# A change to a kernel

A Trainium2 kernel in raw Bass for eight cores. Each change is traced through the code before it is run; then its result is given, and at the end why.

## The inputs

From the reference program:

~~~python
kernel_name = 'mk_seq_preln_d1_jaxref_2048_9282ac'
def setup_inputs(seed: int = 0):
    np.random.seed(seed)
    _w = jnp.asarray
    def _L0_attn_setup():
        import jax, jax.numpy as jnp
        import numpy as np
        HIDDEN = 2048
        NUM_HEADS = 16
        HEAD_DIM = HIDDEN // NUM_HEADS
        key = jax.random.key(seed)
        ks = jax.random.split(key, 5)
        B, S, H = (2, 2048, HIDDEN)
        qkv_bound = float(np.sqrt(6.0 / (H + 3 * H)))
        out_bound = float(np.sqrt(6.0 / (H + H)))
        return {'x': jax.random.normal(ks[0], (B, S, H), dtype=jnp.float32), 'W_qkv': jax.random.uniform(ks[1], (3 * H, H), minval=-qkv_bound, maxval=qkv_bound, dtype=jnp.float32), 'b_qkv': jnp.zeros((3 * H,), dtype=jnp.float32), 'W_out': jax.random.uniform(ks[2], (H, H), minval=-out_bound, maxval=out_bound, dtype=jnp.float32), 'b_out': jnp.zeros((H,), dtype=jnp.float32)}
    _L0_attn_in = _L0_attn_setup()
    def _L0_ffn_setup():
        import jax, jax.numpy as jnp
        import numpy as np
        H = 2048
        M = 512
        E = 8
        TOP_K = 2
        N_SHARED = 2
        MS = M * N_SHARED
        B, S = (2, 1024)
        key = jax.random.key(seed)
        ks = jax.random.split(key, 9)
        sc = 0.02
        return {'hidden_states': jax.random.normal(ks[0], (B, S, H), dtype=jnp.float32), 'gate_w': jax.random.normal(ks[1], (E, H), dtype=jnp.float32) * sc, 'Wg': jax.random.normal(ks[2], (E, H, M), dtype=jnp.float32) * sc, 'Wu': jax.random.normal(ks[3], (E, H, M), dtype=jnp.float32) * sc, 'Wd': jax.random.normal(ks[4], (E, M, H), dtype=jnp.float32) * sc, 'sWg': jax.random.normal(ks[5], (H, MS), dtype=jnp.float32) * sc, 'sWu': jax.random.normal(ks[6], (H, MS), dtype=jnp.float32) * sc, 'sWd': jax.random.normal(ks[7], (MS, H), dtype=jnp.float32) * sc}
    _L0_ffn_in = _L0_ffn_setup()
    _d = {
        "L0_attn_x": _L0_attn_in["x"],
        "L0_attn_W_qkv": _L0_attn_in["W_qkv"],
        "L0_attn_b_qkv": _L0_attn_in["b_qkv"],
        "L0_attn_W_out": _L0_attn_in["W_out"],
        "L0_attn_b_out": _L0_attn_in["b_out"],
        "L0_ffn_gate_w": _L0_ffn_in["gate_w"],
        "L0_ffn_Wg": _L0_ffn_in["Wg"],
        "L0_ffn_Wu": _L0_ffn_in["Wu"],
        "L0_ffn_Wd": _L0_ffn_in["Wd"],
        "L0_ffn_sWg": _L0_ffn_in["sWg"],
        "L0_ffn_sWu": _L0_ffn_in["sWu"],
        "L0_ffn_sWd": _L0_ffn_in["sWd"],
    }
    _x0 = _d["L0_attn_x"]
    _d["L0_attn_x"] = jax.random.normal(jax.random.fold_in(jax.random.key(seed), 1), (4, 4096, 2048), dtype=_x0.dtype)
    del _x0
    return _d
~~~

## The kernel

This version passes the check below. Parts that the changes do not touch are left out, as marked.

~~~python
import contextlib
import math
import numpy as np
import concourse.bass as bass
import concourse.mybir as mybir
from concourse.bass_utils import run_bass_kernel_spmd
F32 = mybir.dt.float32
U32 = mybir.dt.uint32
I32 = mybir.dt.int32
BF16 = mybir.dt.bfloat16
AF = mybir.ActivationFunctionType
ALU = mybir.AluOpType
AX = mybir.AxisListType
H = 2048
NH = 16
HD = 128
IC = 16
NEXP = 8
M = 512
MS = 1024
NQ = 4
NB = 39
NSLOT = 128 * (NB + 1)
SCL = 1.0 / math.sqrt(HD)
def build_nc(S=4096):
    OWN = S // 2
    nQT = OWN // 128
# ... lines 28 to 31 left out
    def dram(n, shp, dt, kind):
        return nc.dram_tensor(n, shp, dt, kind=kind).ap()
# ... lines 34 to 51 left out
    hT_s = dram("hT_s", [nQT, 128, H], BF16, "Internal")
    td_s = dram("td_s", [nQT, 128, MS], BF16, "Internal")
# ... lines 54 to 57 left out
    with contextlib.ExitStack() as top:
        def alloc(stack):
            return lambda n, shp, dt: stack.enter_context(nc.sbuf_tensor(n, shp, dt))
        def palloc(stack):
            return lambda n, cols, dt=F32: stack.enter_context(nc.psum_tensor(n, [128, cols], dt))
        def sem(n):
            return top.enter_context(nc.semaphore(n))
        def sems(n, k):
            return [sem(f"{n}{j}") for j in range(k)]
# ... lines 67 to 77 left out
            psC = ps("psC", 512)
            psD = ps("psD", 512)
# ... lines 80 to 85 left out
        sb = alloc(top)
# ... lines 87 to 91 left out
        ident_bf = sb("ident_bf", [128, 128], BF16)
        maskt_bf = sb("maskt_bf", [128, 256], BF16)
        SCOLS = 19968
# ... lines 95 to 122 left out
        with contextlib.ExitStack() as pf:
# ... lines 124 to 141 left out
            d_sb = sb("d_sb", [128, 16], F32)
            e_sb = sb("e_sb", [128, 16], F32)
# ... lines 144 to 157 left out
                bnb_6 = [sb(f"bnb6_{k}", [128, 24], F32) for k in range(2)]
            with contextlib.ExitStack() as p7:
                sb = alloc(p7)
                with contextlib.ExitStack() as pw:
                    wd_7 = [[alloc(pw)(f"wd7_{k}_{i}", [128, NEXP * 512], BF16) for i in range(8)] for k in range(2)]
                w_7 = [[sb(f"w7_{k}_{i}", [128, NEXP * 256], BF16) for i in range(IC)] for k in range(2)]
                hg_7 = [sb(f"hg7_{k}", [128, H], BF16) for k in range(3)]
                hb_7 = [sb(f"hb7_{k}", [128, H], BF16) for k in range(2)]
                sil_7 = [sb(f"sil7_{k}", [128, 512], F32) for k in range(2)]
                td_7 = [sb(f"td7_{k}", [128, 128], BF16) for k in range(2)]
                cum = [sb(f"cum{k}", [128, 384], F32) for k in range(2)]
                with contextlib.ExitStack() as pt:
                    tdT = alloc(pt)("tdT", [128, NQ * NB * 128], BF16)
                with contextlib.ExitStack() as pt:
                    sb = alloc(pt)
                    hT_7 = [sb(f"hT7_{k}", [128, H], BF16) for k in range(3)]
                    tds_7 = [sb(f"tds7_{k}", [128, MS], BF16) for k in range(2)]
                    tdsT_7 = [sb(f"tdsT7_{k}", [128, MS], BF16) for k in range(2)]
                    big = [sb(f"big{k}", [128, 1280], F32) for k in range(2)]
            with contextlib.ExitStack() as p7:
                sb = alloc(p7)
                swd_sb = [sb(f"swd_sb{k}", [128, 8192], BF16) for k in range(2)]
                ht_8 = [sb(f"ht8_{k}", [128, H], F32) for k in range(3)]
                tds_8 = [sb(f"tds8_{k}", [128, MS], BF16) for k in range(2)]
                sb("gap8", [128, 2048], BF16)
                y_8 = [[sb(f"y8_{k}{j}", [128, H], F32) for j in range(2)] for k in range(3)]
                sb("gap9", [128, 8192], BF16)
                ys_8 = [sb(f"ys8_{k}", [128, 1024], F32) for k in range(4)]
        const_ld = sem("const_ld")
        ident_ld = sem("ident_ld")
        const_v = sem("const_v")
        x_ld = sems("x_ld", 2)
        ln_bn = sem("ln_bn")
# ... lines 191 to 217 left out
        o_mm = sem("o_mm")
# ... lines 219 to 222 left out
        ht_ev = sem("ht_ev")
        hT_st = sems("hT_st", 2)
        lg_mm = sem("lg_mm")
        lg_v = sem("lg_v")
        rt_v = sem("rt_v")
        rt_x = sem("rt_x")
        rt_mm = sem("rt_mm")
        rt_s = sem("rt_s")
# ... lines 231 to 235 left out
        hT_ld = sems("hT_ld", 3)
        sg_mm = sem("sg_mm")
        sg_s = sem("sg_s")
        sg_v = sem("sg_v")
        st_tp = sem("st_tp")
        st_ev = sem("st_ev")
        td_st = sems("td_st", 2)
# ... lines 243 to 248 left out
        sil_s = sem("sil_s")
        td_v = sem("td_v")
# ... lines 251 to 264 left out
        def tile_width(g, kt):
            return 512 if kt < 8 * g else 512 - 128 * ((kt - 8 * g) % 4)
# ... lines 267 to 288 left out
        LAG = 38
# ... lines 290 to 322 left out
        def projection_order(h):
            for c in range(nC):
                kinds = "vkq" if c % 2 == 0 else "vk"
                for kind in kinds:
                    for part in range(4):
                        yield ("pj", h, c, kind, part), 0.92
                    if kind == "k":
                        yield ("vturn", h, c), 0.35
                yield ("xl", 8 * h + c + 2), 0.0
# ... lines 332 to 371 left out
        def chunk_last(gc):
            h, c = divmod(gc, nC)
            return pj_no[(h, c, "q" if c % 2 == 0 else "k")]
        def head_last_tile(h):
            return unit_tiles[4 * h + 3][-1]
        def projections_done(E):
            E.wait_ge(pj_mm, len(pj_no))
            E.wait_ge(pj_ev, len(pj_no))
        def attention_done(E):
            projections_done(E)
            E.wait_ge(vt_mm, NH * nC)
            E.wait_ge(vt_ev, NH * nC)
            E.wait_ge(st_mm, len(st_no))
            E.wait_ge(st_v, len(st_no))
            E.wait_ge(ex_s, len(batches))
            E.wait_ge(av_mm, len(tiles))
            E.wait_ge(nm_v, 2 * len(units))
            E.wait_ge(sum_g, len(tiles))
            for k in range(2):
                E.wait_ge(at_st[k], 16 * len(units) // 2)
        def outproj_done(E):
            E.wait_ge(o_mm, 4 * nQT)
            E.wait_ge(o_ev, 4 * nQT)
            E.wait_ge(ln_xn, nTT + nQT)
            E.wait_ge(lg_mm, nQT)
            E.wait_ge(lg_v, 3 * nQT)
            for j in range(3):
                E.wait_ge(h_st[j], 16 * len(range(j, nQT, 3)))
            for j in range(2):
                E.wait_ge(hn_st[j], 16 * nQT // 2)
                E.wait_ge(hT_st[j], 16 * nQT // 2)
        def shared_done(E):
            E.wait_ge(sg_mm, 4 * nQT)
            E.wait_ge(sg_s, 2 * nQT)
            E.wait_ge(sg_v, 2 * nQT)
            E.wait_ge(st_ev, nQT)
            for j in range(2):
                E.wait_ge(td_st[j], 16 * nQT // 2)
        def rows_done(E):
            for j in range(4):
                E.wait_ge(y_st[j], 16 * len(range(j, 2 * NB, 4)))
        NG = NQ * NB
        block = top.enter_context(nc.Block())
        def store_h(E, qt):
            E.wait_ge(o_ev, 4 * (qt + 1))
            E.dma_start(out=h_s[qt], in_=xt_6[qt % 3][:]).then_inc(h_st[qt % 3], 16)
            E.wait_ge(ln_xn, nTT + qt + 1)
            E.dma_start(out=hn_s[qt * 128:(qt + 1) * 128, :], in_=hn_6[qt % 2][:]).then_inc(hn_st[qt % 2], 16)
        def store_hT(E, qt):
            E.wait_ge(ht_ev, 2 * (qt + 1))
            E.dma_start(out=hT_s[qt], in_=hT_6[qt % 2][:]).then_inc(hT_st[qt % 2], 16)
        @block.sync
        def _(E):
            E.dma_start(out=bqkv_sb[:], in_=bqkv_pc).then_inc(const_ld, 16)
            def store_chunk(c):
                E.wait_ge(ta_ev, 8 * (c + 1))
                E.dma_start(out=xn_s[c], in_=xn_c[c % 2][:]).then_inc(xn_st[c % 2], 16)
# ... lines 429 to 435 left out
            def load_chunk(gc):
                E.wait_ge(pj_mm, chunk_last(gc - 2) + 1)
                if gc - 2 < nC:
                    E.wait_ge(xn_st[gc % 2], 16 * ((gc - 2) // 2 + 1))
                E.wait_ge(xn_st[gc % 2], 16 * (gc % nC // 2 + 1))
                E.dma_start(out=xn_c[gc % 2][:], in_=xn_s[gc % nC]).then_inc(xn_ld[gc % 2], 16)
# ... lines 442 to 454 left out
            def load_rows(qt):
                if qt >= 3:
                    E.wait_ge(h_st[qt % 3], 16 * (qt // 3))
                    E.wait_ge(ln_xn, nTT + qt - 2)
                row = 1024 * (qt // 4) + 128 * (qt % 4)
                E.dma_start(out=xt_6[qt % 3][:], in_=x_seq[row:row + 128, :]).then_inc(xr_ld[qt % 3], 16)
            def load_heads(g):
                if g >= 3:
                    E.wait_ge(o_mm, 8 * (g - 2))
                E.dma_start(out=attn_c[g % 3][:].rearrange("p (h s) -> p h s", h=NH),
                            in_=at_s[:, :, g * 256:(g + 1) * 256].rearrange("h p s -> p h s")).then_inc(ac_ld[g % 3], 16)
# ... lines 466 to 475 left out
                if qt + 2 < nQT:
                    load_rows(qt + 2)
                if qt % 2 == 1 and qt // 2 + 3 < nQT // 2:
                    load_heads(qt // 2 + 3)
                if qt >= 1:
                    store_hT(E, qt - 1)
            store_hT(E, nQT - 1)
            outproj_done(E)
            def store_tds(t):
                E.wait_ge(st_ev, t + 1)
                E.dma_start(out=td_s[t], in_=tdsT_7[t % 2][:]).then_inc(td_st[t % 2], 16)
            for t in range(nQT):
                if t >= 3:
                    E.wait_ge(sg_mm, 4 * (t - 2))
                E.dma_start(out=hT_7[t % 3][:], in_=hT_s[t]).then_inc(hT_ld[t % 3], 16)
                if t >= 4:
                    store_tds(t - 4)
                if t == 8:
                    E.wait_ge(list_st, 16 * 32)
                    E.dma_start(out=list_sb[:], in_=list_s.rearrange("(p b) o -> p (b o)", p=128)).then_inc(list_ld, 16)
            for t in range(nQT - 4, nQT):
                store_tds(t)
            for m in range(2 * NB):
                half, b = divmod(m, NB)
                E.wait_ge(y_v, m + 1)
                E.wait_ge(y_s2, m + 1)
                E.dma_start(out=y_s[b * 128:(b + 1) * 128, half * 1024:(half + 1) * 1024],
                            in_=ys_8[m % 4][:]).then_inc(y_st[m % 4], 16)
            def load_last(t):
                if t >= 3:
                    E.wait_ge(o_st, 16 * (t - 2))
                else:
                    E.wait_ge(y_mm, 2 * NB)
                E.dma_start(out=ht_8[t % 3][:], in_=h_s[t]).then_inc(h8_ld[t % 3], 16)
                if t >= 2:
                    E.wait_ge(f_mm, 4 * (t - 1))
                else:
                    E.wait_ge(y_mm, 4 * NB)
                E.dma_start(out=tds_8[t % 2][:], in_=td_s[t]).then_inc(t8_ld[t % 2], 16)
            load_last(0)
            load_last(1)
# ... lines 517 to 524 left out
        def _(E):
            E.dma_start(out=ident_bf[:], in_=ident_in).then_inc(ident_ld, 16)
            E.dma_start(out=maskt_bf[:], in_=maskt_in).then_inc(ident_ld, 16)
            def load_weights(h):
                if h >= 2:
                    E.wait_ge(pj_mm, chunk_last(8 * (h - 2) + 7) + 1)
                for j in range(3):
                    E.dma_start(out=w_sb[3 * (h % 2) + j][:], in_=wqkv_t[16 * j + h]).then_inc(w_ld[h % 2], 16)
# ... lines 533 to 561 left out
            E.dma_start(out=below[:], in_=below_in).then_inc(cst_g, 16)
            E.dma_start(out=bout_bf[:], in_=bout_row).then_inc(cst_g, 16)
            E.memset(zero_sb[:], 0).then_inc(zero_v, 1)
            E.memset(ones_b[:], 1.0).then_inc(zero_v, 1)
            attention_done(E)
            for i in range(4):
                E.dma_start(out=swgu_sb[:, i * 8192:(i + 1) * 8192], in_=swgu[i]).then_inc(swgu_ld, 16)
            def load_quarter(q, i):
                if i == 0 and q >= 2:
                    E.wait_ge(gu_mm, NB * (q - 1))
                if q < NQ:
                    E.dma_start(out=w_7[q % 2][i][:], in_=wgu[q, i]).then_inc(w7_ld[q % 2], 16)
                else:
                    E.dma_start(out=wd_7[q % 2][i][:], in_=wdh[q - NQ, i]).then_inc(w7_ld[q % 2], 16)
            outproj_done(E)
            for i in range(IC):
                load_quarter(0, i)
            E.wait_ge(list_z, 16)
            E.wait_ge(cst_ld, 16 * 2)
            E.wait_ge(rt_v, 24)
            for j in range(32):
                E.indirect_dma_start(out=list_s, out_offset=bass.IndirectOffsetOnAxis(ap=row_u[:, j:j + 1], axis=0),
                                     in_=tokid[:, j % 16:j % 16 + 1], in_offset=None).then_inc(list_st, 16)
            def gather(n):
                if n >= 3:
                    E.wait_ge(hb_mm, 2 * (n - 2))
                b = n % NB
                E.indirect_dma_start(out=hg_7[n % 3][:], out_offset=None, in_=hn_s,
                                     in_offset=bass.IndirectOffsetOnAxis(ap=list_sb[:, b:b + 1], axis=0)
                                     ).then_inc(hg_ld[n % 3], 16)
            E.wait_ge(list_ld, 16)
            for n in range(3):
                gather(n)
            shared_done(E)
            for n in range(3, NG):
                q, b = divmod(n, NB)
                gather(n)
                if 4 <= b < 4 + (16 if q + 1 < NQ else 8):
                    load_quarter(q + 1, b - 4)
            for i in range(8):
                load_quarter(NQ + 1, i)
            E.wait_ge(y_mm, 2 * NB)
            for i in range(2):
                E.dma_start(out=swd_sb[i][:], in_=swd[i]).then_inc(swd_ld, 16)
            E.wait_ge(y_mm, 4 * NB)
            rows_done(E)
            for t in range(nQT):
# ... lines 609 to 615 left out
        def _(E):
            def cols(a, n):
                return [a[:, i * 128:(i + 1) * 128] for i in range(n)]
            E.wait_ge(ident_ld, 32)
            E.wait_ge(const_v, 4)
            def turn_x(t):
                E.wait_ge(ln_xn, t + 1)
                for b in range(2):
                    if 2 * t + b >= 2:
                        E.wait_ge(ta_ev, 2 * t + b - 1)
                    for i in range(8):
                        mm = E.transpose((tb, tb2)[b][:, i * 128:(i + 1) * 128],
                                         xn_a[t % 2][:, (8 * b + i) * 128:(8 * b + i + 1) * 128], ident_bf[:])
                    mm.then_inc(ta_mm, 1)
            def project(h, c, kind, part):
                r = pj_no[(h, c, kind)]
# ... lines 632 to 644 left out
                if part == 3:
                    mm.then_inc(pj_mm, 1)
            def turn_v(h, c):
                n = nC * h + c
                E.wait_ge(pj_ev, pj_no[(h, c, "v")] + 1)
                if n >= 1:
                    E.wait_ge(vt_ev, n)
                else:
                    E.wait_ge(ta_ev, 7)
                if h == 0:
                    E.wait_ge(ta_ev, min(8 * (c + 1) + 7, 8 * nC))
                for i in range(4):
                    mm = E.transpose(tb[:, i * 128:(i + 1) * 128], vt_sb[n % 2][:, i * 128:(i + 1) * 128], ident_bf[:])
                mm.then_inc(vt_mm, 1)
            def project_chunk0(c):
                for kind in ("vkq" if c % 2 == 0 else "vk"):
                    for part in range(4):
                        project(0, c, kind, part)
                turn_v(0, c)
# ... lines 664 to 671 left out
            def ring_free(item):
                if st_no[item] >= 3:
                    E.wait_ge(st_v, st_no[item] - 2)
                elif st_no[item] == 2:
                    E.wait_ge(ta_ev, 8 * nC)
                return sp[st_no[item] % 3]
# ... lines 678 to 724 left out
            attention_done(E)
            def turn_h(qt):
                E.wait_ge(ln_xn, nTT + qt + 1)
                for b in range(2):
                    if qt >= 1:
                        E.wait_ge(ht_ev, 2 * (qt - 1) + b + 1)
                    for i in range(8):
                        mm = E.transpose(psT[b][:, i * 128:(i + 1) * 128],
                                         hn_6[qt % 2][:, (8 * b + i) * 128:(8 * b + i + 1) * 128], ident_bf[:])
                    mm.then_inc(ht_mm, 1)
            def gate_logits(qt):
                E.wait_ge(ht_ev, 2 * (qt + 1))
                if qt >= 1:
                    E.wait_ge(lg_v, 3 * (qt - 1) + 1)
                for i in range(IC):
                    mm = E.matmul(psC[:, 0:8], hT_6[qt % 2][:, i * 128:(i + 1) * 128], gate_bf[:, i * 8:(i + 1) * 8],
                                  start=(i == 0), stop=(i == IC - 1))
                mm.then_inc(lg_mm, 1)
            E.wait_ge(cst_g, 16 * 18)
            for qt in range(nQT):
# ... lines 745 to 747 left out
                for oc in range(4):
# ... lines 749 to 752 left out
                    for i in range(16):
                        if r == 0:
                            E.wait_ge(wout_ld, 16 * 16)
                        mm = E.matmul(ps4[r % 4][:], attn_c[g % 3][:, i * 256 + qt % 2 * 128:i * 256 + qt % 2 * 128 + 128],
                                      wout_sb[:, i * H + oc * 512:i * H + oc * 512 + 512],
                                      start=False, stop=(i == 15))
                    mm.then_inc(o_mm, 1)
                if qt >= 1:
                    turn_h(qt - 1)
                if qt >= 2:
                    gate_logits(qt - 2)
            turn_h(nQT - 1)
            gate_logits(nQT - 2)
            gate_logits(nQT - 1)
            def shared_up(t):
                if t == 0:
                    E.wait_ge(swgu_ld, 16 * 4)
                    E.wait_ge(o_ev, 4 * nQT)
                E.wait_ge(hT_ld[t % 3], 16 * (t // 3 + 1))
                for half in range(2):
                    for what in range(2):
                        if t >= 1 and what == 0:
                            E.wait_ge(sg_s, 2 * (t - 1) + half + 1)
                        if t >= 1 and what == 1:
                            E.wait_ge(sg_v, 2 * (t - 1) + half + 1)
                        for i in range(IC):
                            o = i * 2048 + what * 1024 + half * 512
                            mm = E.matmul(ps4[2 * what + half][:], hT_7[t % 3][:, i * 128:(i + 1) * 128],
                                          swgu_sb[:, o:o + 512], start=(i == 0), stop=(i == IC - 1))
                        mm.then_inc(sg_mm, 1)
            def turn_shared(t):
                E.wait_ge(sg_v, 2 * (t + 1))
                if t >= 2:
                    E.wait_ge(st_ev, t - 1)
                else:
                    E.wait_ge(ht_ev, 2 * nQT)
                for i in range(8):
                    mm = E.transpose(psT[t % 2][:, i * 128:(i + 1) * 128], tds_7[t % 2][:, i * 128:(i + 1) * 128], ident_bf[:])
                mm.then_inc(st_tp, 1)
            for t in range(nQT):
                shared_up(t)
                if t == 0:
                    E.wait_ge(rt_v, 2)
                    E.wait_ge(lg_v, 3 * nQT)
                    E.wait_ge(zero_v, 2)
                    E.matmul(psC[:, 0:256], below[:], oh[:], start=True, stop=True)
                    E.matmul(psC[:, 256:512], ones_b[:], oh[:], start=True, stop=True).then_inc(rt_mm, 1)
                else:
                    turn_shared(t - 1)
            turn_shared(nQT - 1)
            def turn_rows(n):
                E.wait_ge(hg_ld[n % 3], 16 * (n // 3 + 1))
                for b in range(2):
                    if n == 0:
                        E.wait_ge(st_ev, nQT)
                    elif b == 0:
                        E.wait_ge(hb_s, n)
                    else:
                        E.wait_ge(hb_v, n)
                    for i in range(8):
                        mm = E.transpose(psT[b][:, i * 128:(i + 1) * 128],
                                         hg_7[n % 3][:, (8 * b + i) * 128:(8 * b + i + 1) * 128], ident_bf[:])
                    mm.then_inc(hb_mm, 1)
            def gate_up(n):
                q, b = divmod(n, NB)
# ... lines 818 to 821 left out
                if n >= 2:
                    E.wait_ge(td_v, n - 1)
                elif n == 0:
                    E.wait_ge(rt_v, 28)
                at, twice = block_start(b)
                temps = []
                for i in range(IC):
                    mm = E.matmul((psC, psD)[n % 2][:, 0:256], hb_7[n % 2][:, i * 128:(i + 1) * 128],
                                  w_7[q % 2][i][:, bass.ds(at, 256)], start=(i == 0), stop=(i == IC - 1))
                    temps += mm.ins.regs_accessed()[0]
                mm.then_inc(gu_mm, 1)
                release(at, twice, temps)
            def turn_td(n):
                E.wait_ge(td_v, n + 1)
                if n >= 2:
                    E.wait_ge(tt_v, n - 1)
                elif n == 0:
                    E.wait_ge(sg_v, 2 * nQT)
                E.transpose(psU[n % 2][:, 0:128], td_7[n % 2][:], ident_bf[:]).then_inc(tt_mm, 1)
            starts = [E.alloc_register(f"start{k}") for k in range(13)]
            def block_start(b):
                if b % 13 == 0:
                    E.reg_load(starts, base_i[0:1, b:b + 13])
                at = E.snap(starts[b % 13], min_val=0, max_val=256 * (NEXP - 1))
                return at, E.lower_val(at * 2)
            def release(at, twice, temps):
                for name in temps:
                    E.free_register(bass.RegisterHandle(name, twice.engine))
                E.free_register(twice)
                E.free_register(at.val)
# ... lines 852 to 861 left out
            E.wait_ge(tt_v, NG)
            E.wait_ge(td_v, NG)
            for m in range(2 * NB):
                half, b = divmod(m, NB)
# ... lines 866 to 898 left out
        def _(E):
# ... lines 900 to 904 left out
            def norm(n, xa, xn, smt, bnb):
                for i in range(4):
                    E.bn_stats(bnb[:, i * 6:(i + 1) * 6], xa[:, i * 512:(i + 1) * 512]).then_inc(ln_bn, 1)
                E.wait_ge(ln_bn, 4 * (n + 1))
                E.bn_aggr(smt[:, 0:2], bnb[:]).then_inc(ln_mv, 1)
                E.wait_ge(ln_rs, n + 1)
                E.wait_ge(ln_mv, n + 1)
                E.tensor_scalar(xn[:], xa[:], smt[:, 0:1], smt[:, 3:4], ALU.subtract, ALU.mult).then_inc(ln_xn, 1)
# ... lines 913 to 963 left out
            E.wait_ge(cst_ld, 16 * 2)
            def choose(t):
                E.wait_ge(lg_mm, t + 1)
                E.tensor_copy(lgt[:, t * 8:(t + 1) * 8], psC[:, 0:8]).then_inc(lg_v, 1)
                E.wait_ge(lg_v, 3 * t + 1)
                E.max(mx8[:, t * 8:(t + 1) * 8], lgt[:, t * 8:(t + 1) * 8]).then_inc(lg_v, 1)
                E.wait_ge(lg_v, 3 * t + 2)
                E.max_index(ix8[:, t * 8:(t + 1) * 8], mx8[:, t * 8:(t + 1) * 8], lgt[:, t * 8:(t + 1) * 8]).then_inc(lg_v, 1)
            for qt in range(nQT):
                k = qt % 3
                E.wait_ge(xr_ld[k], 16 * (qt // 3 + 1))
                for oc in range(4):
                    r = qt * 4 + oc
                    E.wait_ge(o_mm, r + 1)
                    E.tensor_add(xt_6[k][:, oc * 512:(oc + 1) * 512], ps4[r % 4][:],
                                 xt_6[k][:, oc * 512:(oc + 1) * 512]).then_inc(o_ev, 1)
                E.wait_ge(o_ev, 4 * (qt + 1))
                if qt >= 2:
                    E.wait_ge(hn_st[qt % 2], 16 * (qt // 2))
                    E.wait_ge(ht_mm, 2 * (qt - 1))
                norm(nTT + qt, xt_6[k], hn_6[qt % 2], sm_6[qt % 2], bnb_6[qt % 2])
                if qt >= 3:
                    choose(qt - 3)
            for t in range(nQT - 3, nQT):
                choose(t)
            def shared_product(t):
                for half in range(2):
                    E.wait_ge(sg_mm, 4 * t + 2 * half + 2)
                    E.wait_ge(sg_s, 2 * t + half + 1)
                    if t >= 2:
                        E.wait_ge(st_tp, t - 1)
                    E.tensor_mul(tds_7[t % 2][:, half * 512:(half + 1) * 512], sil_7[half][:], ps4[2 + half][:]).then_inc(sg_v, 1)
            jt = lambda a: a.rearrange("p (j e) -> p j e", e=8)
            E.wait_ge(lg_v, 3 * nQT)
            E.tensor_copy(ixf[:].rearrange("p (k t) -> p t k", k=2),
                          ix8[:].rearrange("p (t e) -> p t e", e=8)[:, :, 0:2]).then_inc(rt_v, 1)
            E.wait_ge(rt_v, 1)
            E.tensor_tensor(jt(oh[:]), ixf[:].unsqueeze(2).to_broadcast([128, 32, 8]),
                            counts[:, 0:8].unsqueeze(1).to_broadcast([128, 32, 8]), ALU.is_equal).then_inc(rt_v, 1)
            mt = mx8[:].rearrange("p (t e) -> p t e", e=8)
            E.tensor_sub(d_sb[:].unsqueeze(2), mt[:, :, 1:2], mt[:, :, 0:1]).then_inc(rt_v, 1)
            outproj_done(E)
            for k in range(2):
                E.memset(cum[k][:, 0:128], 0.0).then_inc(rt_v, 1)
                E.memset(n_blk[k][:, 0:4], 0.0).then_inc(rt_v, 1)
            E.wait_ge(rt_mm, 1)
            E.tensor_copy(cum[0][:, 128:384], psC[:, 256:512]).then_inc(rt_v, 1)
            for i in range(5):
                sh = 8 << i
                E.wait_ge(rt_v, 8 + i)
                E.tensor_add(cum[(i + 1) % 2][:, 128:384], cum[i % 2][:, 128:384],
                             cum[i % 2][:, 128 - sh:384 - sh]).then_inc(rt_v, 1)
            shared_product(0)
            total = cum[1]
            more = big[0][:, 0:128].rearrange("p (e j) -> p e j", j=16)
            E.wait_ge(rt_v, 13)
            E.tensor_tensor(more, total[:, 376:384].unsqueeze(2).to_broadcast([128, 8, 16]),
                            counts[:, 8:24].unsqueeze(1).to_broadcast([128, 8, 16]), ALU.is_gt).then_inc(rt_v, 1)
            E.wait_ge(rt_v, 14)
# ... lines 1023 to 1028 left out
            place = big[1][:, 0:256]
            E.tensor_add(place, psC[:, 0:256], total[:, 120:376]).then_inc(rt_v, 1)
            E.wait_ge(rt_v, 19)
            E.scalar_tensor_tensor(jt(place), ends[:, 3:11].unsqueeze(1).to_broadcast([128, 32, 8]), 128.0, jt(place),
# ... lines 1033 to 1060 left out
            E.tensor_copy(base_i[:], base_f[:]).then_inc(rt_v, 1)
            E.wait_ge(rt_s, 1)
            E.tensor_scalar(w_top[:, 0:16], e_sb[:], 1.0, None, ALU.add).then_inc(rt_x, 1)
            E.wait_ge(rt_x, 7)
            E.reciprocal(w_top[:, 0:16], w_top[:, 0:16]).then_inc(rt_x, 1)
            E.wait_ge(rt_x, 8)
            E.tensor_mul(w_top[:, 16:32], e_sb[:], w_top[:, 0:16]).then_inc(rt_v, 1)
            E.wait_ge(rt_v, 28)
            for t in range(1, nQT):
                shared_product(t)
            E.wait_ge(sg_v, 2 * nQT)
            shared_done(E)
            def take_rows(n):
                E.wait_ge(hb_mm, 2 * n + 2)
                if n >= 2:
                    E.wait_ge(gu_mm, n - 1)
                E.tensor_copy(hb_7[n % 2][:, 1024:2048], psT[1][:]).then_inc(hb_v, 1)
            def take_td(n):
                E.wait_ge(tt_mm, n + 1)
                E.tensor_copy(tdT[:, n * 128:(n + 1) * 128], psU[n % 2][:, 0:128]).then_inc(tt_v, 1)
            take_rows(0)
            for n in range(NG):
                if n + 1 < NG:
                    take_rows(n + 1)
                if n >= 2:
                    take_td(n - 2)
                E.wait_ge(gu_mm, n + 1)
                E.wait_ge(sil_s, n + 1)
                if n >= 2:
                    E.wait_ge(tt_mm, n - 1)
                E.tensor_mul(td_7[n % 2][:], sil_7[n % 2][:, 0:128], (psC, psD)[n % 2][:, 128:256]).then_inc(td_v, 1)
            take_td(NG - 2)
            take_td(NG - 1)
            psY = [ps4[0], ps4[1], psC, psD]
            for m in range(2 * NB):
                E.wait_ge(y_mm, 2 * m + 1)
                if m >= 4:
# ... lines 1098 to 1112 left out
        def _(E):
            def root(n, smt):
                E.wait_ge(ln_mv, n + 1)
                E.activation(smt[:, 2:3], smt[:, 1:2], AF.Ln, bias=eps_sb[:], scale=1.0).then_inc(ln_lg, 1)
                E.wait_ge(ln_lg, n + 1)
                E.activation(smt[:, 3:4], smt[:, 2:3], AF.Exp, bias=0.0, scale=-0.5).then_inc(ln_rs, 1)
            E.wait_ge(const_v, 4)
            def tile_x(t):
                root(t, sm_a[t % 2])
                c = t // 4
                if c >= 2 and t % 4 == 0:
                    E.wait_ge(pj_mm, chunk_last(c - 2) + 1)
                    E.wait_ge(xn_st[c % 2], 16 * (c // 2))
                xv = xn_c[c % 2][:].rearrange("p (i s) -> p i s", i=IC)
                for b in range(2):
                    E.wait_ge(ta_mm, 2 * t + b + 1)
                    E.activation(xv[:, 8 * b:8 * b + 8, (t % 4) * 128:(t % 4 + 1) * 128],
                                 (tb, tb2)[b][:].rearrange("p (i s) -> p i s", i=8), AF.Identity).then_inc(ta_ev, 1)
            def take(h, c, kind):
                r = pj_no[(h, c, kind)]
                o = 16 * "qkv".index(kind) + h
                E.wait_ge(pj_mm, r + 1)
                if kind == "q":
# ... lines 1136 to 1138 left out
                    E.activation(q_sb[h % 2][:, g * 512:(g + 1) * 512], pj[r % 2][:], AF.Identity,
                                 bias=sbq_sb[:, o:o + 1], scale=SCL).then_inc(pj_ev, 1)
                elif kind == "k":
                    if h >= 2:
                        E.wait_ge(st_mm, st_no[("qk", head_last_tile(h - 2))] + 1)
                    E.activation(k_sb[h % 2][:, c * 512:(c + 1) * 512], pj[r % 2][:], AF.Identity,
                                 bias=bqkv_sb[:, o:o + 1], scale=1.0).then_inc(pj_ev, 1)
                else:
                    n = nC * h + c
                    if n >= 2:
                        E.wait_ge(vt_mm, n - 1)
                    E.activation(vt_sb[n % 2][:], pj[r % 2][:], AF.Identity,
                                 bias=bqkv_sb[:, o:o + 1], scale=1.0).then_inc(pj_ev, 1)
            def take_v(h, c):
                n = nC * h + c
                E.wait_ge(vt_mm, n + 1)
                if h >= 3:
                    E.wait_ge(av_mm, head_last_tile(h - 3) + 1)
                E.activation(v_sb[h % 3][:, c * 512:(c + 1) * 512], tb[:, 0:512], AF.Identity).then_inc(vt_ev, 1)
            def take_chunk0(c):
                for kind in ("vkq" if c % 2 == 0 else "vk"):
                    take(0, c, kind)
                take_v(0, c)
# ... lines 1162 to 1167 left out
            for item in order:
# ... lines 1169 to 1173 left out
                elif what == "exp":
# ... lines 1175 to 1181 left out
                    E.activation(p_sb[b % 3][:, 0:width], s_sb[:, col:col + width], AF.Exp,
                                 bias=bias_ap[u % 2][:], scale=1.0).then_inc(ex_s, 1)
            attention_done(E)
            def take_h(qt):
                for b in range(2):
                    E.wait_ge(ht_mm, 2 * qt + b + 1)
                    if qt >= 2:
                        E.wait_ge(lg_mm, qt - 1)
                        E.wait_ge(hT_st[qt % 2], 16 * (qt // 2))
                    E.activation(hT_6[qt % 2][:, b * 1024:(b + 1) * 1024], psT[b][:], AF.Identity).then_inc(ht_ev, 1)
            for qt in range(nQT):
                root(nTT + qt, sm_6[qt % 2])
                if qt >= 1:
                    take_h(qt - 1)
            take_h(nQT - 1)
            E.wait_ge(rt_v, 3)
            E.activation(e_sb[:], d_sb[:], AF.Exp, bias=0.0, scale=1.0).then_inc(rt_s, 1)
            outproj_done(E)
            def take_shared(t):
                E.wait_ge(st_tp, t + 1)
                if t >= 2:
                    E.wait_ge(td_st[t % 2], 16 * (t // 2))
                E.activation(tdsT_7[t % 2][:], psT[t % 2][:], AF.Identity).then_inc(st_ev, 1)
            for t in range(nQT):
                for half in range(2):
                    E.wait_ge(sg_mm, 4 * t + 2 * half + 1)
                    if t >= 1:
                        E.wait_ge(sg_v, 2 * (t - 1) + half + 1)
                    E.activation(sil_7[half][:], ps4[half][:], AF.Silu).then_inc(sg_s, 1)
                if t >= 1:
                    take_shared(t - 1)
            take_shared(nQT - 1)
            E.wait_ge(sg_v, 2 * nQT)
            def take_rows(n):
                E.wait_ge(hb_mm, 2 * n + 1)
                if n >= 2:
                    E.wait_ge(gu_mm, n - 1)
                E.activation(hb_7[n % 2][:, 0:1024], psT[0][:], AF.Identity).then_inc(hb_s, 1)
            take_rows(0)
            for n in range(NG):
                if n + 1 < NG:
                    take_rows(n + 1)
                E.wait_ge(gu_mm, n + 1)
                if n >= 2:
                    E.wait_ge(td_v, n - 1)
                E.activation(sil_7[n % 2][:, 0:128], (psC, psD)[n % 2][:, 0:128], AF.Silu).then_inc(sil_s, 1)
            psY = [ps4[0], ps4[1], psC, psD]
            for m in range(2 * NB):
                E.wait_ge(y_mm, 2 * m + 2)
                if m >= 4:
                    E.wait_ge(y_st[m % 4], 16 * (m // 4))
                E.activation(ys_8[m % 4][:, 512:1024], psY[(2 * m + 1) % 4][:], AF.Identity).then_inc(y_s2, 1)
    return nc
def host_prep(X, W_qkv, b_qkv, W_out, b_out, gate_w, Wg, Wu, Wd, sWg, sWu, sWd):
    X = np.asarray(X, dtype=np.float32)
    B_, S_, H_ = X.shape
# ... lines 1238 to 1276 left out
def kernel(L0_attn_x, L0_attn_W_qkv, L0_attn_b_qkv, L0_attn_W_out, L0_attn_b_out,
           L0_ffn_gate_w, L0_ffn_Wg, L0_ffn_Wu, L0_ffn_Wd, L0_ffn_sWg, L0_ffn_sWu,
           L0_ffn_sWd):
    X = np.asarray(L0_attn_x, dtype=np.float32)
# ... lines 1281 to 1285 left out
    Y = np.empty_like(X)
# ... lines 1287 to 1291 left out
~~~

## The check

Each version is built for the chip and then run in the instruction-level simulator with its race detector on. The run must end, and the outputs must be finite and agree with the reference within bounds. A version can fail by a data race, a semaphore race, a deadlock, NaN or inf, wrong values, a read of memory that it has not written, or a refusal by the build. The simulator fills memory that was never written with NaN and refuses most reads of bytes that still belong to an earlier tile.

## Change 1, to the kernel above

~~~diff
--- before.py
+++ after.py
@@ -161,19 +161,20 @@
                 with contextlib.ExitStack() as pw:
                     wd_7 = [[alloc(pw)(f"wd7_{k}_{i}", [128, NEXP * 512], BF16) for i in range(8)] for k in range(2)]
                 w_7 = [[sb(f"w7_{k}_{i}", [128, NEXP * 256], BF16) for i in range(IC)] for k in range(2)]
+                with contextlib.ExitStack() as pt:
+                    sb = alloc(pt)
+                    sil_s7 = [sb(f"sils7_{k}", [128, 512], F32) for k in range(2)]
+                    tds_7 = [sb(f"tds7_{k}", [128, MS], BF16) for k in range(2)]
+                    tdsT_7 = [sb(f"tdsT7_{k}", [128, MS], BF16) for k in range(2)]
+                    hT_7 = [sb(f"hT7_{k}", [128, H], BF16) for k in range(3)]
+                    cum = [sb(f"cum{k}", [128, 384], F32) for k in range(2)]
+                    big = [sb(f"big{k}", [128, 1280], F32) for k in range(2)]
+                sb = alloc(p7)
+                tdT = sb("tdT", [128, NQ * NB * 128], BF16)
                 hg_7 = [sb(f"hg7_{k}", [128, H], BF16) for k in range(3)]
                 hb_7 = [sb(f"hb7_{k}", [128, H], BF16) for k in range(2)]
-                sil_7 = [sb(f"sil7_{k}", [128, 512], F32) for k in range(2)]
+                sil_7 = [sb(f"sil7_{k}", [128, 128], F32) for k in range(2)]
                 td_7 = [sb(f"td7_{k}", [128, 128], BF16) for k in range(2)]
-                cum = [sb(f"cum{k}", [128, 384], F32) for k in range(2)]
-                with contextlib.ExitStack() as pt:
-                    tdT = alloc(pt)("tdT", [128, NQ * NB * 128], BF16)
-                with contextlib.ExitStack() as pt:
-                    sb = alloc(pt)
-                    hT_7 = [sb(f"hT7_{k}", [128, H], BF16) for k in range(3)]
-                    tds_7 = [sb(f"tds7_{k}", [128, MS], BF16) for k in range(2)]
-                    tdsT_7 = [sb(f"tdsT7_{k}", [128, MS], BF16) for k in range(2)]
-                    big = [sb(f"big{k}", [128, 1280], F32) for k in range(2)]
             with contextlib.ExitStack() as p7:
                 sb = alloc(p7)
                 swd_sb = [sb(f"swd_sb{k}", [128, 8192], BF16) for k in range(2)]
@@ -181,7 +182,7 @@
                 tds_8 = [sb(f"tds8_{k}", [128, MS], BF16) for k in range(2)]
                 sb("gap8", [128, 2048], BF16)
                 y_8 = [[sb(f"y8_{k}{j}", [128, H], F32) for j in range(2)] for k in range(3)]
-                sb("gap9", [128, 8192], BF16)
+                sb("gap9", [128, 8192 + NQ * NB * 128], BF16)
                 ys_8 = [sb(f"ys8_{k}", [128, 1024], F32) for k in range(4)]
         const_ld = sem("const_ld")
         ident_ld = sem("ident_ld")
@@ -411,6 +412,7 @@
             for j in range(4):
                 E.wait_ge(y_st[j], 16 * len(range(j, 2 * NB, 4)))
         NG = NQ * NB
+        sh_tile = [nQT - 2, nQT - 1] + list(range(nQT - 2))
         block = top.enter_context(nc.Block())
         def store_h(E, qt):
             E.wait_ge(o_ev, 4 * (qt + 1))
@@ -479,22 +481,27 @@
                     load_heads(qt // 2 + 3)
                 if qt >= 1:
                     store_hT(E, qt - 1)
+            E.wait_ge(o_mm, 4 * nQT)
+            for t in range(3):
+                E.wait_ge(hT_st[t % 2], 16 * (t // 2 + 1))
+                E.dma_start(out=hT_7[t % 3][:], in_=hT_s[t]).then_inc(hT_ld[t % 3], 16)
             store_hT(E, nQT - 1)
-            outproj_done(E)
-            def store_tds(t):
-                E.wait_ge(st_ev, t + 1)
-                E.dma_start(out=td_s[t], in_=tdsT_7[t % 2][:]).then_inc(td_st[t % 2], 16)
-            for t in range(nQT):
-                if t >= 3:
-                    E.wait_ge(sg_mm, 4 * (t - 2))
+            def load_hT(t):
+                E.wait_ge(sg_mm, 4 * t)
+                E.wait_ge(hT_st[t % 2], 16 * (t // 2 + 1))
                 E.dma_start(out=hT_7[t % 3][:], in_=hT_s[t]).then_inc(hT_ld[t % 3], 16)
-                if t >= 4:
-                    store_tds(t - 4)
-                if t == 8:
+            def store_tds(n):
+                E.wait_ge(st_ev, n + 1)
+                E.dma_start(out=td_s[sh_tile[n]], in_=tdsT_7[n % 2][:]).then_inc(td_st[n % 2], 16)
+            for n in range(nQT):
+                if n + 3 < nQT - 2:
+                    load_hT(n + 3)
+                if n >= 1:
+                    store_tds(n - 1)
+                if n == 8:
                     E.wait_ge(list_st, 16 * 32)
                     E.dma_start(out=list_sb[:], in_=list_s.rearrange("(p b) o -> p (b o)", p=128)).then_inc(list_ld, 16)
-            for t in range(nQT - 4, nQT):
-                store_tds(t)
+            store_tds(nQT - 1)
             for m in range(2 * NB):
                 half, b = divmod(m, NB)
                 E.wait_ge(y_v, m + 1)
@@ -565,15 +572,19 @@
             E.memset(ones_b[:], 1.0).then_inc(zero_v, 1)
             attention_done(E)
             for i in range(4):
+                E.wait_ge(o_mm, 4 * (2 * i + 1))
                 E.dma_start(out=swgu_sb[:, i * 8192:(i + 1) * 8192], in_=swgu[i]).then_inc(swgu_ld, 16)
             def load_quarter(q, i):
+                if i == 0 and q == 0:
+                    E.wait_ge(o_mm, 4 * nQT)
+                if i == 0 and q == 1:
+                    E.wait_ge(sg_mm, 4 * nQT)
                 if i == 0 and q >= 2:
                     E.wait_ge(gu_mm, NB * (q - 1))
                 if q < NQ:
                     E.dma_start(out=w_7[q % 2][i][:], in_=wgu[q, i]).then_inc(w7_ld[q % 2], 16)
                 else:
                     E.dma_start(out=wd_7[q % 2][i][:], in_=wdh[q - NQ, i]).then_inc(w7_ld[q % 2], 16)
-            outproj_done(E)
             for i in range(IC):
                 load_quarter(0, i)
             E.wait_ge(list_z, 16)
@@ -590,9 +601,9 @@
                                      in_offset=bass.IndirectOffsetOnAxis(ap=list_sb[:, b:b + 1], axis=0)
                                      ).then_inc(hg_ld[n % 3], 16)
             E.wait_ge(list_ld, 16)
+            outproj_done(E)
             for n in range(3):
                 gather(n)
-            shared_done(E)
             for n in range(3, NG):
                 q, b = divmod(n, NB)
                 gather(n)
@@ -761,44 +772,52 @@
                     turn_h(qt - 1)
                 if qt >= 2:
                     gate_logits(qt - 2)
-            turn_h(nQT - 1)
-            gate_logits(nQT - 2)
-            gate_logits(nQT - 1)
-            def shared_up(t):
-                if t == 0:
+            def shared_up(n):
+                t = sh_tile[n]
+                if n == 0:
                     E.wait_ge(swgu_ld, 16 * 4)
                     E.wait_ge(o_ev, 4 * nQT)
-                E.wait_ge(hT_ld[t % 3], 16 * (t // 3 + 1))
+                if n < 2:
+                    E.wait_ge(ht_ev, 2 * (t + 1))
+                    h = hT_6[t % 2]
+                else:
+                    E.wait_ge(hT_ld[t % 3], 16 * (t // 3 + 1))
+                    h = hT_7[t % 3]
                 for half in range(2):
                     for what in range(2):
-                        if t >= 1 and what == 0:
-                            E.wait_ge(sg_s, 2 * (t - 1) + half + 1)
-                        if t >= 1 and what == 1:
-                            E.wait_ge(sg_v, 2 * (t - 1) + half + 1)
+                        if n >= 1 and what == 0:
+                            E.wait_ge(sg_s, 2 * (n - 1) + half + 1)
+                        if n >= 1 and what == 1:
+                            E.wait_ge(sg_v, 2 * (n - 1) + half + 1)
                         for i in range(IC):
                             o = i * 2048 + what * 1024 + half * 512
-                            mm = E.matmul(ps4[2 * what + half][:], hT_7[t % 3][:, i * 128:(i + 1) * 128],
+                            mm = E.matmul(ps4[2 * what + half][:], h[:, i * 128:(i + 1) * 128],
                                           swgu_sb[:, o:o + 512], start=(i == 0), stop=(i == IC - 1))
                         mm.then_inc(sg_mm, 1)
-            def turn_shared(t):
-                E.wait_ge(sg_v, 2 * (t + 1))
-                if t >= 2:
-                    E.wait_ge(st_ev, t - 1)
+            def turn_shared(n):
+                E.wait_ge(sg_v, 2 * (n + 1))
+                if n >= 2:
+                    E.wait_ge(st_ev, n - 1)
                 else:
                     E.wait_ge(ht_ev, 2 * nQT)
                 for i in range(8):
-                    mm = E.transpose(psT[t % 2][:, i * 128:(i + 1) * 128], tds_7[t % 2][:, i * 128:(i + 1) * 128], ident_bf[:])
+                    mm = E.transpose(psT[n % 2][:, i * 128:(i + 1) * 128], tds_7[n % 2][:, i * 128:(i + 1) * 128], ident_bf[:])
                 mm.then_inc(st_tp, 1)
-            for t in range(nQT):
-                shared_up(t)
-                if t == 0:
+            for n in range(nQT):
+                shared_up(n)
+                if n == 0:
+                    turn_h(nQT - 1)
+                    gate_logits(nQT - 2)
+                if n == 1:
+                    gate_logits(nQT - 1)
+                if n == 2:
                     E.wait_ge(rt_v, 2)
                     E.wait_ge(lg_v, 3 * nQT)
                     E.wait_ge(zero_v, 2)
                     E.matmul(psC[:, 0:256], below[:], oh[:], start=True, stop=True)
                     E.matmul(psC[:, 256:512], ones_b[:], oh[:], start=True, stop=True).then_inc(rt_mm, 1)
-                else:
-                    turn_shared(t - 1)
+                if n >= 1:
+                    turn_shared(n - 1)
             turn_shared(nQT - 1)
             def turn_rows(n):
                 E.wait_ge(hg_ld[n % 3], 16 * (n // 3 + 1))
@@ -971,6 +990,8 @@
                 E.max_index(ix8[:, t * 8:(t + 1) * 8], mx8[:, t * 8:(t + 1) * 8], lgt[:, t * 8:(t + 1) * 8]).then_inc(lg_v, 1)
             for qt in range(nQT):
                 k = qt % 3
+                if qt >= 3:
+                    choose(qt - 3)
                 E.wait_ge(xr_ld[k], 16 * (qt // 3 + 1))
                 for oc in range(4):
                     r = qt * 4 + oc
@@ -982,17 +1003,19 @@
                     E.wait_ge(hn_st[qt % 2], 16 * (qt // 2))
                     E.wait_ge(ht_mm, 2 * (qt - 1))
                 norm(nTT + qt, xt_6[k], hn_6[qt % 2], sm_6[qt % 2], bnb_6[qt % 2])
-                if qt >= 3:
-                    choose(qt - 3)
-            for t in range(nQT - 3, nQT):
-                choose(t)
-            def shared_product(t):
+            choose(nQT - 3)
+            def shared_product(n):
                 for half in range(2):
-                    E.wait_ge(sg_mm, 4 * t + 2 * half + 2)
-                    E.wait_ge(sg_s, 2 * t + half + 1)
-                    if t >= 2:
-                        E.wait_ge(st_tp, t - 1)
-                    E.tensor_mul(tds_7[t % 2][:, half * 512:(half + 1) * 512], sil_7[half][:], ps4[2 + half][:]).then_inc(sg_v, 1)
+                    E.wait_ge(sg_mm, 4 * n + 2 * half + 2)
+                    E.wait_ge(sg_s, 2 * n + half + 1)
+                    if n >= 2:
+                        E.wait_ge(st_tp, n - 1)
+                    E.tensor_mul(tds_7[n % 2][:, half * 512:(half + 1) * 512], sil_s7[half][:],
+                                 ps4[2 + half][:]).then_inc(sg_v, 1)
+            shared_product(0)
+            choose(nQT - 2)
+            shared_product(1)
+            choose(nQT - 1)
             jt = lambda a: a.rearrange("p (j e) -> p j e", e=8)
             E.wait_ge(lg_v, 3 * nQT)
             E.tensor_copy(ixf[:].rearrange("p (k t) -> p t k", k=2),
@@ -1002,6 +1025,7 @@
                             counts[:, 0:8].unsqueeze(1).to_broadcast([128, 32, 8]), ALU.is_equal).then_inc(rt_v, 1)
             mt = mx8[:].rearrange("p (t e) -> p t e", e=8)
             E.tensor_sub(d_sb[:].unsqueeze(2), mt[:, :, 1:2], mt[:, :, 0:1]).then_inc(rt_v, 1)
+            shared_product(2)
             outproj_done(E)
             for k in range(2):
                 E.memset(cum[k][:, 0:128], 0.0).then_inc(rt_v, 1)
@@ -1013,7 +1037,6 @@
                 E.wait_ge(rt_v, 8 + i)
                 E.tensor_add(cum[(i + 1) % 2][:, 128:384], cum[i % 2][:, 128:384],
                              cum[i % 2][:, 128 - sh:384 - sh]).then_inc(rt_v, 1)
-            shared_product(0)
             total = cum[1]
             more = big[0][:, 0:128].rearrange("p (e j) -> p e j", j=16)
             E.wait_ge(rt_v, 13)
@@ -1066,8 +1089,8 @@
             E.wait_ge(rt_x, 8)
             E.tensor_mul(w_top[:, 16:32], e_sb[:], w_top[:, 0:16]).then_inc(rt_v, 1)
             E.wait_ge(rt_v, 28)
-            for t in range(1, nQT):
-                shared_product(t)
+            for n in range(3, nQT):
+                shared_product(n)
             E.wait_ge(sg_v, 2 * nQT)
             shared_done(E)
             def take_rows(n):
@@ -1088,7 +1111,7 @@
                 E.wait_ge(sil_s, n + 1)
                 if n >= 2:
                     E.wait_ge(tt_mm, n - 1)
-                E.tensor_mul(td_7[n % 2][:], sil_7[n % 2][:, 0:128], (psC, psD)[n % 2][:, 128:256]).then_inc(td_v, 1)
+                E.tensor_mul(td_7[n % 2][:], sil_7[n % 2][:], (psC, psD)[n % 2][:, 128:256]).then_inc(td_v, 1)
             take_td(NG - 2)
             take_td(NG - 1)
             psY = [ps4[0], ps4[1], psC, psD]
@@ -1193,25 +1216,27 @@
                 root(nTT + qt, sm_6[qt % 2])
                 if qt >= 1:
                     take_h(qt - 1)
-            take_h(nQT - 1)
-            E.wait_ge(rt_v, 3)
-            E.activation(e_sb[:], d_sb[:], AF.Exp, bias=0.0, scale=1.0).then_inc(rt_s, 1)
-            outproj_done(E)
-            def take_shared(t):
-                E.wait_ge(st_tp, t + 1)
-                if t >= 2:
-                    E.wait_ge(td_st[t % 2], 16 * (t // 2))
-                E.activation(tdsT_7[t % 2][:], psT[t % 2][:], AF.Identity).then_inc(st_ev, 1)
-            for t in range(nQT):
+            def take_shared(n):
+                E.wait_ge(st_tp, n + 1)
+                if n >= 2:
+                    E.wait_ge(td_st[n % 2], 16 * (n // 2))
+                E.activation(tdsT_7[n % 2][:], psT[n % 2][:], AF.Identity).then_inc(st_ev, 1)
+            for n in range(nQT):
                 for half in range(2):
-                    E.wait_ge(sg_mm, 4 * t + 2 * half + 1)
-                    if t >= 1:
-                        E.wait_ge(sg_v, 2 * (t - 1) + half + 1)
-                    E.activation(sil_7[half][:], ps4[half][:], AF.Silu).then_inc(sg_s, 1)
-                if t >= 1:
-                    take_shared(t - 1)
+                    E.wait_ge(sg_mm, 4 * n + 2 * half + 1)
+                    if n >= 1:
+                        E.wait_ge(sg_v, 2 * (n - 1) + half + 1)
+                    E.activation(sil_s7[half][:], ps4[half][:], AF.Silu).then_inc(sg_s, 1)
+                if n == 0:
+                    take_h(nQT - 1)
+                if n == 3:
+                    E.wait_ge(rt_v, 3)
+                    E.activation(e_sb[:], d_sb[:], AF.Exp, bias=0.0, scale=1.0).then_inc(rt_s, 1)
+                if n >= 1:
+                    take_shared(n - 1)
             take_shared(nQT - 1)
             E.wait_ge(sg_v, 2 * nQT)
+            outproj_done(E)
             def take_rows(n):
                 E.wait_ge(hb_mm, 2 * n + 1)
                 if n >= 2:
@@ -1224,7 +1249,7 @@
                 E.wait_ge(gu_mm, n + 1)
                 if n >= 2:
                     E.wait_ge(td_v, n - 1)
-                E.activation(sil_7[n % 2][:, 0:128], (psC, psD)[n % 2][:, 0:128], AF.Silu).then_inc(sil_s, 1)
+                E.activation(sil_7[n % 2][:], (psC, psD)[n % 2][:, 0:128], AF.Silu).then_inc(sil_s, 1)
             psY = [ps4[0], ps4[1], psC, psD]
             for m in range(2 * NB):
                 E.wait_ge(y_mm, 2 * m + 2)
~~~

### Trace

**1. The diff, hunk by hunk.** Derived: `OWN` = 2048, so nQT = 16; NB = 39; NG = 156.
- SBUF: the shared-expert scratch (`sil_s7`, `tds_7`, `tdsT_7`, `hT_7`, `cum`, `big`) follows `w_7`. `tdT` overlays it, and `hg_7`, `hb_7`, a smaller `sil_7` and `td_7` follow.
- `gap9` grows by 19968 columns, which moves `ys_8`.
- `sh_tile` = [14, 15, 0, ..., 13].
- Sync: `hT_7` loads start after `o_mm`, and `store_tds` is reindexed.
- Pool: `swgu` loads gain `o_mm` waits, `load_quarter` gets its own guards, and `outproj_done` moves behind `list_ld`, with `shared_done` removed.
- PE: the first two shared tiles read `hT_6`; turn_h(15), gate_logits(14) and (15) and the routing matmuls are interleaved.
- DVE: `choose` moves ahead of the adds, and shared products 0 to 2 run early.
- ACT: take_h(15), the exp and `outproj_done` move.

**2. SBUF offsets from the p7 base.** `w_7` takes 32 × 4096 = 131072 bytes. The scratch is sil_s7 131072–135168, tds to 139264, tdsT to 143360, hT_7 to 155648, cum to 158720, big to 168960. The second set is tdT 131072–171008, hg to 183296, hb to 191488, sil_7 to 192512, td_7 to 193024. The old end was 199168, so the space shrinks. The last phase ends at 187392, with `ys_8` at 171008, exactly past `tdT`. Before, `ys_8` lay over `hg_7` and `hb_7[0]`; it still does. `wd_7` ends at 131072, inside `gap9`. The output buffers stay clear of live `tdT`.

**3. Does `tdT` overwrite live scratch?** Its only writer is DVE's `take_td`, after `shared_done(E)`. That covers `sg_mm` 64, `sg_s`, `sg_v`, `st_ev` 16 and both `td_st` semaphores, so every reader of `sil_s7`, `tds_7`, `tdsT_7` and `hT_7` has finished. `cum` and `big` appear in DVE's own routing before `rt_v` 28. Closed.

**4. Does the early scratch hit phase-6 buffers?** The phase-6 allocations are left out. `hT_7` loads wait `o_mm` 64; `sil_s7` and `tds_7` follow `sg_mm`, hence every out-projection matmul. That suffices if bytes 131072–155648 held only matmul operands. The size is 24576 bytes, exactly that of three `attn_c` slots of 16 × 256 BF16, which fits that purpose but does not prove it. Likewise `w_7[0]`, 65536 bytes, loads after `o_mm` 64 and matches `wout_sb`. `cum` and `big` are first written after `outproj_done(E)` on DVE, and shared_product(2) before that has waited `sg_mm` 10, so PE's reads of `hT_6` in shared_up(0) and (1) are over too. No printed line contradicts this placement.

**5. Where can `swgu_sb` lie?** It is live through the shared phase. The old code loaded `w_7[0]`, gathered into old `hg_7`, and used old `sil_7`, `hT_7`, `tds_7`, `tdsT_7`, `cum` and `big` in that phase, so it cannot lie under those. New gathers into 171008–183296 fall within bytes the old `hT_7`, `tds_7`, `tdsT_7` and `big` used. `w_7[1]` is the candidate, and `load_quarter(1, 0)` now waits `sg_mm` 64, the last reader. Closed.

**6. Loads and slots of `hT_7`.** Tiles 0, 1, 2 wait `hT_st[t%2]` ≥ 16, 16, 32. load_hT(3) waits `sg_mm` 12: slot 0 held tile 0, position 2, finished at 12. load_hT(7) waits 28; slot 1 held tile 4, position 6, finished at 28. The last, t = 13 at n = 10, waits 52; tile 10 is position 12, finished at 52. Can tile 15's store fill the count for tile 13? take_h(15) itself waits `hT_st[1]` 112 before the store can begin, so no mixing occurs. The Trainium skill's DMA page warns about two in-flight DMAs sharing a semaphore; here they are serial.

**7. Reading `hT_6` directly.** Position 0 is tile 14, `hT_6[0]`, waiting `ht_ev` 30; position 1 is tile 15, `hT_6[1]`, waiting 32. No later take_h overwrites either. Later overlays in `hb_7` are written after `sg_v` 32. Gathers follow `list_ld`, which Sync issues after `store_tds(7)` and so after `st_ev` 8, well past both reads. Closed.

**8. Deadlock at the seam.** PE: up0, turn_h(15), logits 14, up1, logits 15, turn_shared 0, up2, routing, turn_shared 1, up3.
- Logits 14 needs `lg_v` 40, from choose(13), before product 0.
- ACT runs silu 0 and then take_h(15), whose waits are `ht_mm` 32, `lg_mm` 14 and `hT_st[1]` 112; all are met earlier.
- up1 needs product 0 and `ht_ev` 32. Logits 15 needs `lg_v` 43, from choose(14), which needs logits 14.
- Product 1 needs up1; choose(15) needs logits 15. Routing needs `rt_v` 2 and `lg_v` 48, both before product 2.
- Product 2 needs up2, silu 2 and `st_tp` 1. ACT reaches silu 2 after take_shared(0), fed by turn_shared 0. No cycle.

**9. The exp and the long middle.** DVE stops at `rt_s` 1. ACT's exp comes after silu 3, which needs up3 and `sg_v` 5 and 6, given by product 2 before routing. up3 uses tile 1, already loaded. Product 3 is not needed until up4. DVE's `outproj_done` needs store_hT(15), placed after three loads that need only older stores and `o_mm` 64. Closed.

**10. Earlier `choose`.** At qt = 3, choose(0) needs logits 0, issued in PE's qt = 2 iteration behind turn_h(1). The printed inputs come from tiles DVE has already normalized. A middle trip, qt = 8, needs logits 5 in PE iteration 7. PE's hidden bank wait for iteration 7 concerns tile 6's adds if the four-bank ring is followed, already done. No printed dependence points forward.

**11. PSUM and transposed outputs.** up0 waits `o_ev` 64 before `ps4`. turn_shared(0) and (1) wait `ht_ev` 32 before `psT`, later ones `st_ev` n−1. Routing in psC waits `lg_v` 48, so choose(15)'s copy is over. The two `start=True` matmuls there do not accumulate; the skill's PSUM page says only bits are cleared, so the first result stays.

**12. Stores and Sync.** `store_tds(n)` writes `td_s[sh_tile[n]]`, each tile once. take_shared(2) waits `td_st[0]` 16, from store 0, behind load_hT(4) at `sg_mm` 16; up3 precedes turn_shared 2, so it advances. At n = 8 the list wait needs `rt_v` 24, independent of later shared tiles. Pool's `outproj_done` before gather protects `hn_s`. The removed `shared_done` is replaced by the `sg_mm` guard.

**13. Weighing.** No printed order fails. The riskiest new access is the early scratch and `w_7[0]` over phase-6 memory with unfinished row stores; `E.wait_ge(o_mm, 4 * nQT)` closes it for matmul operands, with the placement in unprinted lines as the residual doubt. The forecast is a pass.

Verdict before the run: it passes the check (chance of passing: 83 in 100).

### Result

The version passed the check. It also gave the right result on a Trainium2 chip.

## Why change 1 passed

A near version read memory that it had not written, or went out of bounds:

~~~text
RuntimeError: Attempt to read data for sbuf tensor tdT (id: 157) accessed memory that's potentially conflicting with
  - ys8_0 (line 60, 
~~~

From that version to this one:

~~~diff
--- before.py
+++ after.py
@@ -183,5 +183,5 @@
                 sb("gap8", [128, 2048], BF16)
                 y_8 = [[sb(f"y8_{k}{j}", [128, H], F32) for j in range(2)] for k in range(3)]
-                sb("gap9", [128, 8192], BF16)
+                sb("gap9", [128, 8192 + NQ * NB * 128], BF16)
                 ys_8 = [sb(f"ys8_{k}", [128, 1024], F32) for k in range(4)]
         const_ld = sem("const_ld")
~~~

The place where it could most easily have broken is the new position of `tdT`. It now starts straight after `w_7`, at byte 131072 from the p7 base, and takes 128 × 156 BF16 columns, 39936 bytes, up to 171008. It is filled by `take_td` and kept for the down projection.

The last phase is a separate allocation stack over the same bytes. `swd_sb`, `ht_8`, `tds_8`, `gap8` and `y_8` end at 114688. With the old `sb("gap9", [128, 8192], BF16)`, `ys_8` would start at 131072 and end at 147456, inside `tdT`. The line `sb("gap9", [128, 8192 + NQ * NB * 128], BF16)` moves it to 171008–187392, over `hg_7` and `hb_7[0]`.

The near version differs in that line alone. Its message, a read of `tdT` against `ys8_0`, fits: `ys8_0` covers 131072–135168, the first 16 of the 156 blocks. Likely a later down-projection read met row outputs already stored there; the reading lines are left out.

In the kernel before the change `tdT` lay at 159232–199168, so the short gap was safe. The deciding rule, from code and message, is that buffers in separate stacks can share bytes, and those that do must not be live together.

The trace in hindsight. Step 2 decided it: it puts `ys_8` at 171008, "exactly past `tdT`", and its byte sums recount correctly.

Step 8 has one slip: of take_h(15)'s waits it says "all are met earlier". `ht_mm` 31 and 32 come from turn_h(15), which PE issues after shared_up(0), so after the matmuls that silu 0 awaits. It needs nothing later from ACT, so the no-cycle finding stands.

Step 13 ranked the phase-6 overlay as riskiest, while the near run points to step 2. Step 4 inferred the homes of `attn_c` and `wout_sb` from sizes, step 5 that of `swgu_sb` by elimination, and step 10 assumed a left-out bank wait. The pass shows no conflict there in the simulator; the chip run adds a right result.

To carry over. When a long-lived buffer moves within overlaid allocation stacks, sum the byte ranges of the next phase's buffers too, padding included, and check each one written while the moved buffer is still read.
